# A change to a kernel

A Trainium2 kernel in Tile. Each change is traced through the code before it is run; then its result is given, and at the end why.

## The inputs

From the reference program:

~~~python
kernel_name = 'mk_adaln_ffn_d1_seqx_r4_1ecc4f'
~~~

The reference program's inputs, by name, type and shape:

~~~text
x: float32 [8, 256, 1024]
itok_B_2_6: int32 [8]
L0_cond_W_gate: float32 [2752, 1024]
L0_cond_W_up: float32 [2752, 1024]
L0_cond_W_down: float32 [1024, 2752]
L0_cond_A_gate: float32 [1, 16, 16, 1024]
L0_cond_B_gate: float32 [1, 16, 2752, 16]
L0_cond_A_up: float32 [1, 16, 16, 1024]
L0_cond_B_up: float32 [1, 16, 2752, 16]
L0_cond_A_down: float32 [1, 16, 16, 2752]
L0_cond_B_down: float32 [1, 16, 1024, 16]
L0_ffn_W_gate: float32 [1024, 8]
L0_ffn_b_gate: float32 [8]
L0_ffn_W_e: float32 [8, 1024, 1024]
L0_ffn_b_e: float32 [8, 1024]
~~~

## The kernel

This version passes the check below. Parts that the changes do not touch are left out, as marked.

~~~python
from contextlib import ExitStack
import concourse.bass as bass
import concourse.tile as tile
from concourse import mybir
from concourse.masks import make_identity
from concourse._compat import with_exitstack
F32 = mybir.dt.float32
I32 = mybir.dt.int32
BF16 = mybir.dt.bfloat16
F16 = mybir.dt.float16
AF = mybir.ActivationFunctionType
ALU = mybir.AluOpType
AX = mybir.AxisListType
P = 128
PSUM = bass.MemoryType.PSUM
B, S, H, F = 8, 256, 1024, 2752
R, RANK = 16, 16
E, TOP_K = 8, 2
T = B * S
KC = H // P
TH = T // 2
NB = 512
NTH = TH // P
FC = F // P
TAIL = FC
TW = F - FC * P
GROUPS = [[FC - 1, TAIL]] + [list(range(c, c + 4)) for c in range(0, FC - 1, 4)]
GW = [sum(TW if c == TAIL else P for c in g) for g in GROUPS]
C_OFF, C_MASK = 0, 2
C_TAIL = C_MASK + 2
C_TRI = C_TAIL + 4
C_IOTA = C_TRI + E * E
C_TOK = C_IOTA + P
C_BASE = C_TOK + T // P
C_END = C_BASE + E
C_THR = C_END + E
C_ROW = C_THR + T // P
C_SPARE = C_ROW + 1
NJ = 5
NPOS = E * NJ
C_ALL = C_SPARE + NPOS + 1
SPARE = (NJ + 1) * P
ROOM = NJ * P
NOV = max((TOP_K * T - k * ROOM) // P + k for k in range(TOP_K, TOP_K * T // ROOM + 1))
WB = KC // 2 * NB
FAR = 1 << 13
HALF = P // 2
@with_exitstack
def tile_lora_glu_then_moe(ctx: ExitStack, tc: tile.TileContext, a: dict, out: bass.AP):
    nc = tc.nc
    const = ctx.enter_context(tc.tile_pool(name="const", bufs=1))
    dramp = ctx.enter_context(tc.tile_pool(name="rows", bufs=1, space=bass.MemoryType.DRAM))
    xp = ctx.enter_context(tc.tile_pool(name="x", bufs=1))
    c0 = ctx.enter_context(ExitStack())
    wp = c0.enter_context(tc.tile_pool(name="w", bufs=2))
    up = c0.enter_context(tc.tile_pool(name="u", bufs=2))
    lp = c0.enter_context(tc.tile_pool(name="lora", bufs=1))
    lp2 = c0.enter_context(tc.tile_pool(name="lora2", bufs=1))
    actp = c0.enter_context(tc.tile_pool(name="act", bufs=2))
    condp = c0.enter_context(tc.tile_pool(name="cond", bufs=1))
    psp = ctx.enter_context(tc.tile_pool(name="ps", bufs=8, space=PSUM))
    def psum(name):
        return psp.tile([P, NB], F32, tag="ps", name=name)
    add, sub = ALU.add, ALU.subtract
    def vop(dst, x, y, op):
        nc.vector.tensor_tensor(dst, x, y, op)
    def pop(dst, x, y, op):
        nc.gpsimd.tensor_tensor(dst, x, y, op)
    xt = {}
    def load_x(h, eng, blocks):
        for kh, q in blocks:
            xt[h, kh, q] = xp.tile([P, KC // 2, NB], F32, tag=f"x{kh}{q}", name=f"x{h}_{kh}{q}")
            eng.dma_start(
                xt[h, kh, q].rearrange("p k t -> p (k t)"), a["xq"][h * 4 + kh * 2 + q]
            )
    def sums_x(h):
        t1, t2, t3 = (
            xp.tile([P, KC // 2, NB], F32, tag=f"xt{i}", name=f"xt{h}_{i}") for i in (1, 2, 3)
        )
        b11, b12, b21, b22 = (xt[h, kh, q] for kh, q in ((0, 0), (0, 1), (1, 0), (1, 1)))
        vop(t1, b12, b11, sub)
        vop(t2, b22, t1, sub)
        vop(t3, b22, b12, sub)
        xt[h, "ops"] = (b11, b21, b22, t1, t2, t3)
        return b12, b21, t2
    def last_sum_x(h, s):
        b12, b21, t2 = s
        vop(b12, b21, t2, sub)
        xt[h, "ops"] += (b12,)
    gu_w, d_w = {}, {}
    def sums_w(kind, raw, n, name):
        a11, a12, a22, a21 = (raw[:, i, :n] for i in range(4))
        s2, s3, s4 = (
            wp.tile([P, 2 * P if kind == "d" else NB], F32, tag=f"{kind}s{i}", name=f"{name}_s{i}", bufs=1)[:, :n]
            for i in (2, 3, 4)
        )
        pop(s3, a11, a21, sub)
        pop(a21, a21, a22, add)
        pop(s2, a21, a11, sub)
        pop(s4, a12, s2, sub)
        return a11, a12, a22, a21, s2, s3, s4
    def load_gu(h, c):
        raw = wp.tile([P, 4, NB], F32, tag="gu", name=f"wgu{h}_{c}")
        if c == TAIL:
            nc.sync.dma_start(
                raw.rearrange("p i n -> p (i n)")[:, : KC * P], a["W_tail"]
            )
            gu_w[h, c] = raw
            return
        nc.sync.dma_start(raw.rearrange("p i n -> p (i n)"), a["W_gu"][c])
        gu_w[h, c] = sums_w("gu", raw, NB, f"wgu{h}_{c}")
    def load_d(h, g, i):
        n = len(GROUPS[g]) // 2 * P
        raw = wp.tile([P, 4, 2 * P], F32, tag="d", name=f"wd{h}_{g}_{i}")
        nc.sync.dma_start(
            raw.rearrange("p i n -> p (i n)")[:, : 4 * n], a[f"W_d{g}"][i]
        )
        raw = raw.rearrange("p i n -> p (i n)")[:, : 4 * n].rearrange("p (i n) -> p i n", n=n)
        d_w[h, g, i] = sums_w("d", raw, n, f"wd{h}_{g}_{i}")
    idx = const.tile([P, 2], I32, name="idx")
    nc.scalar.dma_start(idx, a["idx"])
    ctab = const.tile([P, C_ALL], F32, name="ctab")
# ... lines 123 to 126 left out
    utri = const.tile([P, P], BF16, name="utri")
    nc.scalar.dma_start(utri, a["utri"])
    comb = const.tile([P, P], F32, name="comb")
    nc.scalar.dma_start(comb, a["comb"])
    wgate = const.tile([P, KC * E + 32 - E], F32, name="wgate")
    nc.scalar.dma_start(wgate, a["W_router"])
    bgate = const.tile([P, E], F32, name="bgate")
    nc.scalar.dma_start(bgate, a["b_router"].partition_broadcast(P))
    ident = const.tile([P, P], F32, name="ident")
    make_identity(nc, ident)
    ones = const.tile([P, P], BF16, name="ones")
    nc.vector.memset(ones, 1.0)
    cond_rows = dramp.tile([T, H], F32, name="cond_rows")
    idf = const.tile([P, 2], F32, name="idf")
    wrap = const.tile([P, 2], F32, name="wrap")
# ... lines 142 to 145 left out
    rowf = const.tile([P, 2, 2], F32, name="rowf")
    rowi = const.tile([P, 2, 2], I32, name="rowi")
# ... lines 148 to 153 left out
    def gather(dst, table, row):
        return nc.gpsimd.indirect_dma_start(
            out=dst,
            out_offset=None,
            in_=table,
            in_offset=bass.IndirectOffsetOnAxis(ap=row, axis=0),
        )
    def masked(dst, src):
        nc.vector.tensor_tensor(
            dst.rearrange("p (b s) -> p b s", s=S),
            src.rearrange("p (b s) -> p b s", s=S),
            ctab[:, C_MASK : C_MASK + 2].unsqueeze(2).to_broadcast([P, 2, S]),
            ALU.mult,
        )
    lora = {}
    def load_lora_gu(h):
        lora[h, "raw"] = lp.tile([P, H], F32, tag="raw", name=f"raw_gu{h}")
        gather(lora[h, "raw"], a["A_gu"], rows["gu", h])
    def load_lora_d(h):
        lora[h, "bd"] = lp2.tile([P, H], F32, tag="bd", name=f"bd{h}")
        gather(lora[h, "bd"], a["B_d"], rows["d", h])
    def load_lora_group(h, g):
        w = GW[g]
        t = lp.tile([P, NB], F32, tag="bgu", name=f"bgu{h}_{g}", bufs=2)[:, :w]
        gather(t, a[f"B_gu{g}"], rows["gu", h])
        lora[h, "bgu", g] = t
        t = lp.tile([P, NB], F32, tag="ad", name=f"ad{h}_{g}")[:, :w]
        gather(t, a[f"A_d{g}"], rows["d", h])
        lora[h, "ad", g] = t
    def lora_aT(h):
        raw = lora[h, "raw"]
        aT = lora[h, "aT"] = lp.tile([P, KC, P], F32, tag="aT", name=f"aT{h}")
        for k0 in range(0, KC, 4):
            ps = psum(f"ps_aT{h}_{k0}")
            for k in range(4):
                nc.tensor.transpose(
                    ps[:, k * P : (k + 1) * P], raw[:, (k0 + k) * P : (k0 + k + 1) * P], ident
                )
            nc.scalar.copy(aT[:, k0 : k0 + 4, :].rearrange("p k r -> p (k r)"), ps)
    def lora_t(h):
# ... lines 194 to 205 left out
        lora[h, "t"] = lp.tile([P, NB], F32, tag="t", name=f"t{h}")
        masked(lora[h, "t"], ps)
    def lora_rows(banks, w, t):
        for q in range(4):
            strip = slice(32 * q, 32 * q + 32)
            nc.tensor.matmul(
                banks[q],
                w[q][strip, :],
                t[strip, :],
                start=False,
                stop=True,
                skip_group_check=True,
            )
    def products(name, A, X, n, between=None):
        def prod(label, ai, xi, bank=None, stop=True):
            ps = psum(f"ps_{name}{label}") if bank is None else bank
            for j in range(n):
                nc.tensor.matmul(
                    ps,
                    A(ai, j),
                    X(xi, j),
                    start=(j == 0 and bank is None),
                    stop=(j == n - 1 and stop),
                    skip_group_check=True,
                )
            return ps
        p1 = prod("1", 0, 0, stop=False)
        u2 = up.tile([P, NB], F32, tag="u2", name=f"u2_{name}")
        nc.scalar.copy(u2, p1)
        p5 = prod("5", 3, 3, stop=False)
        if between is not None:
            between()
        p6 = prod("6", 4, 4)
        vop(u2, p6, u2, add)
        p7 = prod("7", 5, 5)
        u3 = up.tile([P, NB], F32, tag="u3", name=f"u3_{name}")
        vop(u3, p7, u2, add)
        vop(u2, p5, u2, add)
        prod("2", 1, 1, bank=p1, stop=False)
        p4 = prod("4", 2, 6, stop=False)
        p3 = prod("3", 6, 2, stop=False)
        return p1, p3, p4, p5, u3, u2
    acts = {}
    def act_tile(h, c, q):
        acts[h, c, q] = actp.tile([P, NB], F32, tag=f"a{q}", name=f"a{h}_{c}_{q}", bufs=6)
        return acts[h, c, q]
    def gate(sg, g):
        nc.scalar.activation(sg, g, AF.Sigmoid)
        vop(sg, g, sg, ALU.mult)
    def gate_up(h, g, c, between=None):
        bgu = lora[h, "bgu", g]
        at = GROUPS[g].index(c) * P
        t = lora[h, "t"] if (h, "t") in lora else None
        if c == TAIL:
            return gate_up_tail(h, g, bgu[:, at : at + TW])
        A, X = gu_w.pop((h, c)), xt[h, "ops"]
        X = lambda i, j: xt[h, "ops"][i][:, j, :]
        p1, p3, p4, p5, u3, u4 = products(
            f"gu{h}_{c}", lambda i, j: A[i][:, j * P : (j + 1) * P], X, KC // 2, between
        )
        lora_rows((p1, p3, p4, p5), [bgu[:, at : at + P]] * 4, lora[h, "t"])
        for q, (lo, hi) in enumerate((((None, p1), (p4, u3)), ((p3, u4), (p5, u3)))):
            sg = up.tile([P, NB], F32, tag=f"sg{q}", name=f"sg{h}_{c}_{q}")
            if q == 0:
                gate(sg, p1)
                c21 = up.tile([P, NB], F32, tag="c21", name=f"c21_{h}_{c}", bufs=1)
                vop(c21, p4, u3, add)
                vop(act_tile(h, c, q), c21, sg, ALU.mult)
            else:
                vop(u4, p3, u4, add)
                vop(u3, p5, u3, add)
                gate(sg, u4)
                vop(act_tile(h, c, q), u3, sg, ALU.mult)
    def gate_up_tail(h, g, bgu):
        w = gu_w.pop((h, TAIL)).rearrange("p i n -> p (i n)")
        for q in range(2):
            b = lp2.tile([P, 2, TW], F32, tag="btail", name=f"btail{h}_{q}")
            for m in range(2):
                col = C_TAIL + 2 * m + q
                nc.vector.tensor_scalar(b[:, m, :], bgu, ctab[:, col : col + 1], None, ALU.mult)
            ps = psum(f"ps_tail{h}_{q}")
            for k in range(KC):
# ... lines 288 to 297 left out
            sg = up.tile([P, NB], F32, tag=f"sg{q}", name=f"sgt{h}_{q}")
            gate(sg[:TW], ps[:TW])
            u = up.tile([P, NB], F32, tag="u3", name=f"ut{h}_{q}")
            nc.scalar.copy(u[:TW], ps[TW:])
            t = act_tile(h, TAIL, q)
            nc.gpsimd.memset(t[TW:], 0.0)
            vop(t[:TW], u[:TW], sg[:TW], ALU.mult)
    sums_a = {}
    def act_sums(h, g, j):
        n = len(GROUPS[g]) // 2
        ca, cb = GROUPS[g][j], GROUPS[g][j + n]
        b11, b12, b21, b22 = acts[h, ca, 0], acts[h, ca, 1], acts[h, cb, 0], acts[h, cb, 1]
        t1, t2, t3, t4 = (
            actp.tile([P, NB], F32, tag=f"at{i}", name=f"at{h}_{g}_{j}_{i}") for i in range(4)
        )
        vop(t1, b12, b11, sub)
        vop(t2, b22, t1, sub)
        vop(t3, b22, b12, sub)
        vop(t4, b21, t2, sub)
        sums_a[h, g, j] = (b11, b21, b22, t1, t2, t3, t4)
    def lora_adT(h, g):
        raw, chunks = lora[h, "ad", g], GROUPS[g]
        aT = lora[h, "adT", g] = lp2.tile([P, 4, 64], F32, tag="adT", name=f"adT{h}_{g}")
        ps = psum(f"ps_adT{h}_{g}").rearrange("p (j r) -> p j r", r=P)
        full = len(chunks) - (chunks[-1] == TAIL)
        for j, c in enumerate(chunks):
            w = TW if c == TAIL else P
            nc.tensor.transpose(ps[:w, j, :], raw[:, j * P : j * P + w], ident)
        nc.scalar.copy(aT[:, :full, :], ps[:, :full, :64])
        if full < len(chunks):
            nc.gpsimd.memset(aT[TW:, full, :], 0.0)
            nc.scalar.copy(aT[:TW, full, :], ps[:TW, full, :64])
    def lora_td(h, g):
# ... lines 331 to 343 left out
        if g == 0:
            lora[h, "td"] = lp.tile([P, NB], F32, tag="td", name=f"td{h}")
            nc.vector.tensor_copy(lora[h, "td"], ps)
        else:
            vop(lora[h, "td"], ps, lora[h, "td"], add)
    def lora_td_all(h):
        ps = psum(f"ps_tds{h}")
        nc.tensor.matmul(ps, comb, lora[h, "td"], start=True, stop=True)
        masked(lora[h, "td"], ps)
    cond = {}
    def down(h, g, i, between=None):
        n, last = len(GROUPS[g]) // 2, g == len(GROUPS) - 1
        A = d_w.pop((h, g, i))
        p1, p3, p4, p5, u3, u4 = products(
            f"d{h}_{g}_{i}",
            lambda ai, j: A[ai][:, j * P : (j + 1) * P],
            lambda xi, j: sums_a[h, g, j][xi],
            n,
            between,
        )
        if g == 0:
            for o in range(2):
                for q in range(2):
                    cond[h, 2 * i + o, q] = condp.tile(
                        [P, NB], F32, tag=f"cond{2 * i + o}_{q}", name=f"cond{h}_{2 * i + o}_{q}"
                    )
        d11, d12, d21, d22 = (cond[h, 2 * i + o, q] for o in range(2) for q in range(2))
        if last:
            bd, td = lora[h, "bd"], lora[h, "td"]
            lo, hi = (bd[:, (2 * i + o) * P : (2 * i + o + 1) * P] for o in range(2))
            lora_rows((p1, p3, p4, p5), (lo, lo, hi, hi), td)
        if g == 0:
            nc.scalar.copy(d11, p1)
            vop(d12, p3, u4, add)
            vop(d21, p4, u3, add)
            vop(d22, p5, u3, add)
            return
        vop(d11, p1, d11, add)
        for d, u in ((d12, u4), (d21, u3), (d22, u3)):
            pop(d, d, u, add)
        for d, ps in ((d12, p3), (d21, p4), (d22, p5)):
            vop(d, ps, d, add)
    sel = const.tile([P, 2, NTH, E], BF16, name="sel")
    def router_part(h, i):
        ps = psum(f"ps_route{h}_{i}")
        for q in range(4):
            c = 2 * i + q // 2
            nc.tensor.matmul(
                ps[32 * q : 32 * q + 32, :], wgate[:, c * E : c * E + 32], cond[h, c, q % 2], start=True, stop=True
            )
        if i == 0:
            lora[h, "lgT"] = up.tile([P, NB], F32, tag="c21", name=f"lgT{h}", bufs=1)
            nc.vector.tensor_copy(lora[h, "lgT"], ps)
        else:
            vop(lora[h, "lgT"], ps, lora[h, "lgT"], add)
    def router(h):
        ps = psum(f"ps_logit{h}")
        for c in range(4):
            nc.tensor.transpose(
                ps[:, c * P : (c + 1) * P], lora[h, "lgT"][:, c * P : (c + 1) * P], ident
            )
        parts = ps.rearrange("p (c m q e) -> p q c m e", m=2, q=2, e=32)
        lg = const.tile([P, 2, 4, E], F32, tag="lg", name=f"lg{h}")
        nc.vector.tensor_tensor(
            lg,
            parts[:, :, :, 0, :E],
            bgate.unsqueeze(1).unsqueeze(1).to_broadcast([P, 2, 4, E]),
            add,
        )
        nc.vector.tensor_tensor(lg, parts[:, :, :, 1, :E], lg, add)
        lg = lg.rearrange("p q c e -> p (q c) e")
        full = [P, NTH, E, E]
        own = lg.unsqueeze(3).to_broadcast(full)
        other = lg.unsqueeze(2).to_broadcast(full)
        beats, ties = (
            up.tile([P, NB], F32, tag=tag, name=f"{tag}cmp{h}").rearrange(
                "p (t e j) -> p t e j", e=E, j=E
            )
            for tag in ("u2", "u3")
        )
        tri = ctab[:, C_TRI:C_IOTA].rearrange("p (e j) -> p e j", j=E)
        nc.vector.tensor_tensor(beats, other, own, ALU.is_gt)
        nc.vector.tensor_tensor(ties, other, own, ALU.is_equal)
        nc.vector.tensor_tensor(ties, ties, tri.unsqueeze(1).to_broadcast(full), ALU.mult)
        nc.vector.tensor_tensor(beats, beats, ties, ALU.add)
        rank = const.tile([P, NTH, E], F32, tag="rank", name=f"rank{h}")
        nc.vector.tensor_reduce(rank, beats, AX.X, ALU.add)
        nc.vector.tensor_scalar(sel[:, h], rank, float(TOP_K), 1.0, ALU.is_lt, ALU.mult)
    cnt = const.tile([P, 2, E], F32, name="cnt")
    base1 = const.tile([P, E], F32, name="base1")
    NK = TOP_K * NTH
    def behind(ins, others):
        for o in others:
            tc.add_manual_dep(
                ins.ins,
                o.ins.name,
                mybir.DependencyInfo(mybir.DependencyClass.NoSync, mybir.DependencyReason.DATA),
                reason="this goes first",
            )
    def small(shape, name, dt=F32, tag=None):
        return const.tile(shape, dt, tag=tag or name, name=name)
    def lower_higher(pos):
        slot = small([P, TOP_K, NTH], "slot")
        both = small([P, NTH], "both")
        nc.vector.tensor_reduce(slot[:, 1, :], pos, AX.X, ALU.max)
        nc.vector.tensor_reduce(both, pos, AX.X, ALU.add)
        vop(slot[:, 0, :], both, slot[:, 1, :], sub)
        return slot.rearrange("p k t -> p (k t)")
    def tokens(h, slot, n, tile_tags, lanes, pool=up):
        def onehot(tag, name):
            return pool.tile([P, 2 * NB], F16, tag=tag, name=name, bufs=2)
        tilei = small([P, NK], "tilei", I32)
        tilef = small([P, NK], "tilef")
        lane = small([P, NK], "lane")
        nc.vector.tensor_copy(tilei, slot)
        nc.vector.tensor_scalar(tilei, tilei, 7, None, ALU.arith_shift_right)
        nc.vector.tensor_copy(tilef, tilei)
        nc.vector.scalar_tensor_tensor(lane, tilef, -float(P), slot, ALU.mult, add)
        tile1, tok1 = (
            onehot(tag, f"{nm}{h}_{n}")[:, : NK * n].rearrange("p (k t) -> p k t", t=n)
            for nm, tag in zip(("tile1", "tok1"), tile_tags)
        )
        iota = ctab[:, C_IOTA : C_IOTA + P]
        nc.vector.tensor_tensor(
            tile1,
            tilef.unsqueeze(2).to_broadcast([P, NK, n]),
            iota[:, :n].unsqueeze(1).to_broadcast([P, NK, n]),
            ALU.is_equal,
        )
        number = ctab[:, C_TOK + h * NTH : C_TOK + (h + 1) * NTH]
        pop(
            tok1.rearrange("p (k t) n -> p k t n", k=TOP_K),
            tile1.rearrange("p (k t) n -> p k t n", k=TOP_K),
            number.unsqueeze(1).unsqueeze(3).to_broadcast([P, TOP_K, NTH, n]),
            ALU.mult,
        )
        lane1 = {}
        for c in range(0, NK, 8):
            lane1[c] = onehot(lanes[c // 8], f"lane{h}_{n}_{c}").rearrange(
                "p (k t) -> p k t", t=P
            )
            nc.vector.tensor_tensor(
                lane1[c],
                lane[:, c : c + 8].unsqueeze(2).to_broadcast([P, 8, P]),
                iota.unsqueeze(1).to_broadcast([P, 8, P]),
                ALU.is_equal,
            )
        def product(first=()):
            bank = psum(f"ps_token{h}_{n}")[:, :n]
            for k in range(NK):
                ins = nc.tensor.matmul(
                    bank,
                    lane1[k // 8 * 8][:, k % 8, :],
                    tok1[:, k, :],
                    start=(k == 0),
                    stop=(k == NK - 1),
                )
                if k == 0:
                    behind(ins, first)
            return bank, ins
        return product
    token0 = const.tile([P, NPOS], F32, name="token0")
    gidx = const.tile([P, NPOS], I32, name="gidx")
    sidx = const.tile([P, NPOS], I32, name="sidx")
    parts = const.tile([P, 4], I32, name="parts")
    gidx0, sidx0, gidx1, sidx1 = (parts[:, i : i + 1] for i in range(4))
    cnti = const.tile([P, E + 1], I32, name="cnti")
    def indices(g, s, token, spare):
        n = token.shape[-1]
        nc.vector.tensor_scalar(g, token, -1.0, 0.0, add, ALU.max)
        empty = small([P, NPOS], "empty")[:, :n]
        nc.vector.scalar_tensor_tensor(empty, token, 1.0, spare, ALU.is_lt, ALU.mult)
        return nc.vector.scalar_tensor_tensor(s, token, -1.0, empty, add, add)
    def places(h, first=()):
        s2 = sel[:, h].rearrange("p t e -> p (t e)")
        ps = psum(f"ps_place{h}")[:, : NTH * E]
        ins = nc.tensor.matmul(ps, utri, s2, start=True, stop=False, skip_group_check=True)
        behind(ins, first)
        for d in range(1, NTH):
            nc.tensor.matmul(
# ... lines 524 to 529 left out
            )
        slots = small([P, NTH, E], "lg")
        base = base1 if h else ctab[:, C_BASE : C_BASE + E]
        vop(
            slots,
# ... lines 535 to 539 left out
    def route(h, first=(), middle=()):
        slots = places(h, first)
        pc = psum(f"ps_count{h}")[:, :E]
        for t in range(NTH):
            last = nc.tensor.matmul(pc, ones, sel[:, h, t, :], start=(t == 0), stop=(t == NTH - 1))
        for part in middle:
            last = part([last])
        full = [P, NTH, E]
        end = ctab[:, C_END : C_END + E]
        pos = small(full, "rank")
        vop(pos, slots, end.unsqueeze(1).to_broadcast(full), ALU.is_ge)
        nc.vector.scalar_tensor_tensor(pos, pos, float(FAR), slots, ALU.mult, add)
        vop(pos, pos, sel[:, h], ALU.mult)
        slot = lower_higher(pos)
        spare = ctab[:, C_SPARE : C_SPARE + NPOS + 1]
        if h == 0:
            vop(base1, pc, ctab[:, C_BASE : C_BASE + E], add)
            nc.vector.tensor_copy(cnt[:, 0], pc)
            nc.vector.tensor_scalar(
                cnti[:, E:], cnt[:, 0, :1], float(P), 1.0, ALU.is_lt, ALU.mult
            )
            product = tokens(h, slot, NPOS, ("sg0", "sg1"), ("sg0", "sg1"))
            def rest():
                nc.vector.tensor_copy(token0, product()[0])
                indices(gidx0, sidx0, token0[:, :1], spare[:, :1])
            return rest
        bank, last = tokens(h, slot, NPOS, ("u3", "u3"), ("u2", "u2"))([last])
        token = small([P, NPOS], "token")
        vop(token, bank, token0, add)
        ins = indices(gidx, sidx, token, spare[:, :NPOS])
        ins2 = nc.vector.tensor_tensor(cnt[:, 1], pc, cnt[:, 0], add)
        behind(ins2, [ins])
        nc.vector.tensor_copy(cnti[:, :E], cnt[:, 1])
        second = small([P, 1], "second")
        behind(nc.vector.tensor_copy(second, bank[:, :1]), [ins2])
        indices(gidx1, sidx1, second, spare[:, NPOS:])
        return last
    def rows_part(h, i, first=()):
        for t in range(0, NTH, 2):
            ps = psum(f"ps_row{h}_{i}_{t}")
            for u in range(2):
                for o in range(2):
                    ins = nc.tensor.transpose(
                        ps[:, (2 * u + o) * P : (2 * u + o + 1) * P],
                        cond[h, 2 * i + o, t // 4][:, (t % 4 + u) * P : (t % 4 + u + 1) * P],
                        ident,
                    )
                    if t + u + o == 0:
                        behind(ins, first)
            tag = f"{'a' if h else 'sg'}{t // 2 % 2}"
            bufs = 6 if h else 2
            row = (actp if h else up).tile(
                [P, 2, 2 * P], F32, tag=tag, name=f"row{h}_{i}_{t}", bufs=bufs
            )
            nc.scalar.copy(row.rearrange("p u c -> p (u c)"), ps)
            t0 = h * TH + t * P
            nc.sync.dma_start(
                cond_rows[t0 : t0 + 2 * P, 2 * i * P : (2 * i + 2) * P].rearrange(
                    "(u p) c -> p u c", p=P
                ),
                row,
            )
        return ins
    W, WS, bias = {}, {}, {}
    W[0] = None
    def load_e(e):
        m = e % 2
        if m == 0 and W[0] is None:
            W[0] = {
                (kh, nh): xp.tile([P, WB], F32, tag=f"x{kh}{nh}", name=f"we_{kh}{nh}")
# ... lines 610 to 612 left out
            WS[0] = [xp.tile([P, WB], F32, tag=f"xt{i}", name=f"ws_{i}") for i in (1, 2, 3)]
# ... lines 614 to 616 left out
        ]
    def sums_e(e, which, first=()):
        b11, b12, b21, b22 = (W[e % 2][kh, nh] for kh in range(2) for nh in range(2))
        t = WS[e % 2]
        for i in which:
            x, y = ((b12, b11), (b22, t[0]), (b22, b12), (b21, t[1]))[i]
            behind(nc.vector.tensor_tensor(t[i], x, y, sub), first)
    lo, hi = slice(0, HALF), slice(HALF, P)
    adds, earlier = [], []
    issued = []
    def indirect(dst, src, col):
        return nc.gpsimd.indirect_dma_start(
            out=dst,
            out_offset=None,
            in_=src,
            in_offset=bass.IndirectOffsetOnAxis(ap=col, axis=0),
        )
    def relu(dst, src):
        nc.scalar.activation(dst, src, AF.Relu, scale=1.0 / TOP_K)
    def rows_transposed(g, gT, st, i):
        for k0 in range(0, KC, 4):
            ps = psum(f"ps_g{i}_{k0}")
            for k in range(4):
                nc.tensor.transpose(
                    ps[:, k * P : (k + 1) * P], g[:, (k0 + k) * P : (k0 + k + 1) * P], ident
                )
            nc.scalar.copy(gT[:, k0 : k0 + 4, :].rearrange("p k t -> p (k t)"), ps)
        if st is None:
            return gT
        a11, a12, a21, a22 = (
            gT[:, kh * 4 : kh * 4 + 4, rows] for rows in (lo, hi) for kh in range(2)
        )
        s1, s2, s3, s4 = (st[:, i] for i in range(4))
        vop(s1, a21, a22, add)
        vop(s2, s1, a11, sub)
        vop(s3, a11, a21, sub)
        issued.append(nc.vector.tensor_tensor(s4, a12, s2, sub))
        return a11, a12, a22, s1, s2, s3, s4
    def strassen(i, A, blocks, t, b1, b0, new, first=()):
        a11, a12, a22, s1, s2, s3, s4 = A
        b11, b12, b21, b22 = (blocks[kh, nh] for kh in range(2) for nh in range(2))
        t1, t2, t3, t4 = t
        px, py, pz, pw = (psum(f"ps_{n}{i}") for n in "xyzw")
        one = [(px[lo], a11, b11, k, k == 0, True) for k in range(4)]
        one += [(py[lo], s4, b22, k, k == 0, k == 3) for k in range(4)]
        one += [(pz[lo], s3, t3, k, k == 0, k == 1) for k in (0, 1)]
        one += [(px[lo], a12, b21, k, False, k == 3) for k in range(4)]
        two = [(py[hi], s1, t1, k, k == 0, k == 3) for k in range(4)]
        two += [(pz[hi], s2, t2, k, k == 0, k == 3) for k in range(4)]
        two += [(pw[hi], s3, t3, k, k == 2, k == 3) for k in (2, 3)]
        two += [(px[hi], a22, t4, k, k == 0, k == 3) for k in range(4)]
        u, v, y = new("u"), new("v"), new("y")
        for n, pair in enumerate(zip(one, two)):
            for dst, w, x, k, start, stop in pair:
                ins = nc.tensor.matmul(
                    dst,
                    w[:, k, :],
                    x[:, k * NB : (k + 1) * NB],
                    start=start,
                    stop=stop,
                    skip_group_check=True,
                )
                if n == 0:
                    behind(ins, first)
            if n == 3:
                vop(u[lo], px[lo], b1[lo], add)
        vop(u[lo], pz[hi], u[lo], add)
        vop(v[lo], py[hi], u[lo], add)
        vop(u[lo], pz[lo], u[lo], add)
        vop(v[hi], pw[hi], u[lo], add)
        z1 = new("z1")
        vop(z1, py, v, add)
        relu(y[:, NB:], z1)
        z0 = new("z0")
        vop(z0, px, b0, add)
        vop(z0[hi], z0[hi], v[hi], add)
        relu(y[:, :NB], z0)
        return y
    def sum_bias(dst, b, first=()):
        b0, b1 = b[:, :NB], b[:, NB:]
        behind(nc.vector.tensor_copy(dst[lo], b0[lo]), first)
        behind(nc.vector.tensor_tensor(dst[hi], b0[hi], b1[hi], sub), first)
    def add_rows(y, n, col):
        added = nc.gpsimd.indirect_dma_start(
            out=out,
            out_offset=bass.IndirectOffsetOnAxis(ap=col[:n], axis=0),
            in_=y[:n],
            in_offset=None,
            compute_op=ALU.add,
        )
        for w in earlier:
            tc.add_manual_dep(
                added.ins,
                w.ins.name,
                mybir.DependencyInfo(mybir.DependencyClass.Sync, mybir.DependencyReason.DATA),
                reason="the output's rows",
            )
        for w in adds:
            tc.declare_no_dep(added.ins, w.ins, reason="other tokens of the same expert")
        behind(added, issued)
        return added
    pre = {}
    def pre_loads():
        rows = wp.tile([P, 4, NB], F32, tag="gu", name="pre_rows").rearrange("p i n -> p (i n)")
        pre["g"], pre["gT"] = rows[:, :H], rows[:, H:].rearrange("p (k t) -> p k t", t=P)
        pre["b"] = lp.tile([P, H], F32, tag="raw", name="pre_b")
        indirect(pre["g"], cond_rows[:TH, :], gidx0)
        nc.scalar.dma_start(pre["b"], a["b_e"][:1, :].partition_broadcast(P))
    def pre_sums():
        pre["b0"] = up.tile([P, NB], F32, tag="sg0", name="pre_b0")
        sum_bias(pre["b0"], pre["b"])
    def pre_rows():
        t4 = wp.tile([P, 4, NB], F32, tag="gu", name="pre_t4").rearrange("p i n -> p (i n)")
        WS[0].append(t4)
        sums_e(0, (3,))
        st = lp.tile([P, 4, KC // 2, HALF], F32, tag="aT", name="pre_s")
        pre["A"] = rows_transposed(pre["g"], pre["gT"], st, "pre")
        issued.clear()
    def pre_tile(first):
        tags = {"u": ("bgu", 2), "v": ("bgu", 2), "z1": ("ad", 1), "z0": ("t", 1)}
        def new(kind):
            if kind == "y":
                return pre["g"]
            tag, bufs = tags[kind]
            return lp.tile([P, NB], F32, tag=tag, name=f"pre_{kind}", bufs=bufs)
        y = strassen("pre", pre["A"], W[0], WS[0], pre["b"][:, NB:], pre["b0"], new, first)
        return add_rows(y, P, sidx0)
    load_lora_gu(0)
    NG, NI = len(GROUPS), KC // 2
    x_sums = {}
    for h in range(2):
        done = set()
        def group_loads(g):
            if g < NG and (h, "bgu", g) not in lora:
                load_lora_group(h, g)
        def one_gate_up(g, c, between=None):
            if c in done or c == TAIL:
                return
            done.add(c)
            if (h, c) not in gu_w:
                load_gu(h, c)
            gate_up(h, g, c, between)
        def begin():
            if h == 0:
                lora_aT(h)
            lora_t(h)
            load_gu(h, TAIL)
            gate_up_tail(h, 0, lora[h, "bgu", 0][:, P : P + TW])
            last_sum_x(h, x_sums[h])
            if h == 1:
                finish(0)
        def finish(h):
            router_part(h, NI - 1)
            router(h)
            rows_part(h, NI - 1)
        for g, chunks in enumerate(GROUPS):
            group_loads(g)
# ... lines 774 to 786 left out
            for j in range(len(chunks) // 2):
                act_sums(h, g, j)
            last = g == NG - 1
            if h == 0 and g == 1:
                earlier[:] = [
                    tc.keep_in_program_order(nc.gpsimd.dma_start(o, x))
                    for o, x in ((out[:T, :], a["x"]), (out[T:, :], a["x"][:SPARE, :]))
                ]
                load_lora_gu(1)
            if h == 0 and last:
                load_x(1, nc.gpsimd, ((0, 0), (0, 1), (1, 1), (1, 0)))
            for i in range(NI):
                load_d(h, g, i)
                def between():
                    if i == 0:
                        lora_td_all(h)
                    else:
                        router_part(h, i - 1)
                        if h == 0:
                            rows_part(h, i - 1)
                down(h, g, i, between if last else None)
                if h == 1 and g == 1:
                    if i == 0:
                        tokens0 = route(0)
                    elif i == 2:
                        tokens0()
                if h == 1 and last:
                    if i == 0:
                        load_e(0)
                        pre_loads()
                        sums_e(0, (0,))
                        pre_sums()
                    elif i == 1:
                        sums_e(0, (2, 1))
                    elif i == 2:
                        pre_rows()
                if h == 0 and last and i == 1:
                    lora_aT(1)
                    x_sums[1] = sums_x(1)
                if h == 0 and last and i == 2:
                    load_gu(1, GROUPS[0][0])
            if h == 0 and last:
                load_lora_d(1)
    router_part(1, NI - 1)
    router(1)
    last = rows_part(1, 0, [rows_part(1, NI - 1)])
    last = route(1, [last], [lambda first, i=i: rows_part(1, i, first) for i in (1, 2)])
    adds.append(pre_tile([last]))
    c0.close()
    wep = ctx.enter_context(tc.tile_pool(name="we", bufs=1))
    gp = ctx.enter_context(tc.tile_pool(name="gathered", bufs=3))
    pools = (gp, wep)
    braw = [pools[m].tile([P, H], F32, name=f"b{m}", bufs=1) for m in range(2)]
    bsum = [pools[m].tile([P, NB], F32, name=f"bsum{m}", bufs=1) for m in range(2)]
    W[1] = {
        (kh, nh): wep.tile([P, WB], F32, name=f"we1_{kh}{nh}") for nh in range(2) for kh in range(2)
    }
    WS[0][3] = gp.tile([P, WB], F32, name="ws_4", bufs=1)
    WS[1] = [wep.tile([P, WB], F32, name=f"ws1_{i}") for i in range(4)]
    def load_bias(e):
        nc.sync.dma_start(braw[e % 2], a["b_e"][e : e + 1, :].partition_broadcast(P))
    gathered = {}
    def load_rows(i, col):
        gathered[i] = gp.tile([P, H], F32, tag="g", name=f"g{i}")
        issued.append(indirect(gathered[i], cond_rows, col))
    def transposed(i, sums=True):
        gT = gp.tile([P, KC, P], F32, tag="gT", name=f"gT{i}")
        st = None
        if sums:
            st = gp.tile([P, 4, KC // 2, HALF], F32, tag="s", name=f"s{i}", bufs=3)
        return gT, rows_transposed(gathered.pop(i), gT, st, i)
    def out_tile(name):
        return gp.tile([P, H], F32, tag="y", name=f"y{name}", bufs=2)
    def whole(i, A, m):
        def new(kind):
            if kind == "y":
                return out_tile(i)
            return gp.tile([P, NB], F32, tag=kind[0], name=f"{kind}_{i}", bufs=2)
        return strassen(i, A, W[m], WS[m], braw[m][:, NB:], bsum[m], new)
    def plain(i, gT, m, parts):
        n, cols = P // parts, H // max(parts, 2)
        y = out_tile(f"{i}_{parts}")
        for half in range(2 if parts == 1 else 1):
            strips = [(half, slice(0, P))] if parts == 1 else [
                (j, slice(j * n, (j + 1) * n)) for j in range(parts)
            ]
            ps = psum(f"ps_e{i}_{parts}_{half}")
            for k in range(KC):
                for j, lanes in strips:
                    nh, c = divmod(j * cols, NB)
                    c += k % 4 * NB
                    nc.tensor.matmul(
                        ps[lanes, :cols],
                        gT[:, k, :n],
                        W[m][k // 4, nh][:, c : c + cols],
                        start=(k == 0),
                        stop=(k == KC - 1),
                    )
            z = gp.tile([P, NB], F32, tag="z", name=f"z{i}_{parts}_{half}", bufs=2)
            for j, lanes in strips:
                at = j * cols
                vop(z[lanes, :cols], ps[lanes, :cols], braw[m][lanes, at : at + cols], add)
                relu(y[:n, at : at + cols], z[lanes, :cols])
        return y
    def value(table, i):
        return nc.values_load(
            table[:1, i : i + 1], skip_runtime_bounds_check_because="worked out on VectorE"
        )
    def empty_tile(i, col):
        y = out_tile(f"{i}_none")
        nc.vector.memset(y[: HALF // 2], 0.0)
        return add_rows(y, HALF // 2, col)
    def one_tile(i, n, at, gT, A):
        m, col = i // NJ % 2, columns(i)[1]
        done = []
        with tc.If(n > at + HALF) as full:
            done.append(add_rows(whole(i, A, m), P, col))
        if at < 0:
            with full.Else():
                done.append(empty_tile(i, col))
            return done
        with full.Else():
            with tc.If(n > at + HALF // 2) as half:
                done.append(add_rows(plain(i, gT, m, 2), HALF, col))
            with half.Else():
                with tc.If(n > at) as some:
                    done.append(add_rows(plain(i, gT, m, 4), HALF // 2, col))
                with some.Else():
                    done.append(empty_tile(i, col))
        return done
    def columns(i):
        if i == NJ - 1:
            return gidx1, sidx1
        c = i + 1 if i < NJ else i
        return gidx[:, c : c + 1], sidx[:, c : c + 1]
    AHEAD = 4
    for i in range(3):
        load_rows(i, columns(i)[0])
    load_bias(0)
    first = list(issued)
    sums_e(0, (3,), first)
    ready = {i: transposed(i) for i in range(2)}
    sum_bias(bsum[0], braw[0], issued)
    for e in range(E):
        n = value(cnti, e)
        for j in range(NJ):
            i = e * NJ + j
            if i == 0:
                load_rows(3, columns(3)[0])
            if i + AHEAD < NPOS:
                load_rows(i + AHEAD, columns(i + AHEAD)[0])
            if i == NJ - 1:
                tile_done = one_tile(i, value(cnti, E), -HALF, *ready.pop(i))
            else:
                tile_done = one_tile(i, n, (j + (e == 0)) * P, *ready.pop(i))
            adds += tile_done
            issued.clear()
            if e + 1 < E:
                if j == 0:
                    for ins in load_e(e + 1):
                        if e == 0:
                            for row in first:
                                tc.add_manual_dep(
# ... lines 950 to 953 left out
                                    ),
                                    reason="rows first",
                                )
                    load_bias(e + 1)
                else:
                    sums_e(e + 1, ((), (0, 2), (1, 3), (), ())[j], tile_done)
            for k in ((i + 2,), (i + 2,), (i + 2, i + 3), (), (i + 2,))[j]:
                if k < NPOS:
                    ready[k] = transposed(k)
            if e + 1 < E and j == 3:
                sum_bias(bsum[(e + 1) % 2], braw[(e + 1) % 2], tile_done)
        earlier[:] = adds
        adds.clear()
    NTT = T // P
    op = ctx.enter_context(tc.tile_pool(name="over", bufs=1))
    def osmall(shape, name, dt=F32):
        return op.tile(shape, dt, tag=name, name=name)
    over = osmall([P, E, NTT], "over")
    ins = nc.vector.tensor_tensor(
        over,
        cnt[:, 1].unsqueeze(2).to_broadcast([P, E, NTT]),
        ctab[:, C_THR : C_THR + NTT].unsqueeze(1).to_broadcast([P, E, NTT]),
        ALU.is_gt,
    )
    behind(ins, earlier)
    ntile = osmall([P, E], "ntile")
    nc.vector.tensor_reduce(ntile, over, AX.X, add)
    novf = osmall([P, 1], "novf")
    nc.vector.tensor_reduce(novf, ntile, AX.X, add)
    nov = const.tile([P, 1], I32, name="nov")
    nc.vector.tensor_copy(nov, novf)
    nover = value(nov, 0)
    with tc.If(nover > 0):
        before = osmall([P, E, E], "before")
# ... lines 988 to 1000 left out
        )
        token = osmall([P, NPOS], "token")[:, :NOV]
        for h in range(2):
            full = [P, NTH, E]
# ... lines 1005 to 1011 left out
            nc.vector.scalar_tensor_tensor(pos, pos, float(FAR), sel[:, h], add, ALU.mult)
            bank = tokens(h, lower_higher(pos), NOV, ("u", "u"), ("v", "v"), gp)()[0]
            if h == 0:
                nc.vector.tensor_copy(token, bank)
            else:
                vop(token, bank, token, add)
        ogidx, osidx, owidx = (osmall([P, NOV], n, I32) for n in ("ogidx", "osidx", "owidx"))
        spare = ctab[:, C_SPARE + NPOS : C_SPARE + NPOS + 1]
        indices(ogidx, osidx, token, spare.to_broadcast([P, NOV]))
        past = osmall([P, NOV, E - 1], "past")
        nc.vector.tensor_tensor(
# ... lines 1023 to 1032 left out
        with ExitStack() as nested:
            for t in range(NOV):
                if t:
                    nested.enter_context(tc.If(nover > t))
                col = owidx[:, t : t + 1]
                for (kh, nh), dst in W[0].items():
                    indirect(dst, a[f"W_e{kh}{nh}"], col)
                indirect(braw[0], a["b_e128"], col)
                load_rows(NPOS + t, ogidx[:, t : t + 1])
                y = plain(NPOS + t, transposed(NPOS + t, False)[0], 0, 1)
                earlier[:] = [add_rows(y, P, osidx[:, t : t + 1])]
                issued.clear()
def kernel(
# ... lines 1046 to 1049 left out
):
# ... lines 1051 to 1053 left out
    def rows_of_A(m):
        return np.asarray(m)[0].reshape(R * RANK, -1)
    def rows_of_B(m):
        return np.asarray(m)[0].transpose(0, 2, 1).reshape(R * RANK, -1)
# ... lines 1058 to 1061 left out
    ctab[:, C_OFF + 1] = p % RANK
    ctab[:, C_MASK : C_MASK + 2] = 0.5 * ((p // RANK)[:, None] % 2 == np.arange(2))
    ctab[:, C_TAIL : C_TAIL + 4] = strip[:, None] == np.arange(4)
    ctab[:, C_TRI:C_IOTA] = (np.arange(E)[None, :] < np.arange(E)[:, None]).reshape(-1)
    ctab[:, C_IOTA:C_TOK] = p
    ctab[:, C_TOK:C_BASE] = (np.arange(T) + 1).reshape(-1, P).T
# ... lines 1068 to 1070 left out
    ctab[:, C_ROW] = p
    region = np.append(np.arange(NPOS) % NJ, NJ)
    ctab[:, C_SPARE:] = T + 1 + p[:, None] + region * P
    batch = (strip % 2) * 2 + (p // RANK) % 2
    batch = np.stack([batch, batch + 4], axis=1)
    def blocks(m, rows, cols):
        m = m[rows]
        return m.reshape(-1, P, m.shape[1])[:, :, cols].transpose(1, 0, 2).reshape(P, -1)
# ... lines 1079 to 1087 left out
    router = np.zeros((P, KC * E + 32 - E), np.float32)
    router[:, : KC * E] = blocks(np.asarray(L0_ffn_W_gate), slice(0, H), slice(0, E))
    K0, K1 = slice(0, H // 2), slice(H // 2, H)
    ins = {
# ... lines 1092 to 1094 left out
        "xq": np.stack(
            [
                blocks(xT, k, slice(t0, t0 + NB))
                for h in range(2)
                for k in (K0, K1)
# ... lines 1100 to 1104 left out
        "W_gu": np.stack(
            [
                np.concatenate(
                    [
                        blocks(w, k, slice(c * P, (c + 1) * P))
                        for w, k in ((WgT, K0), (WgT, K1), (WuT, K1), (WuT, K0))
                    ],
# ... lines 1112 to 1115 left out
        ),
        "W_tail": blocks(
            np.concatenate([WgT[:, FC * P :], WuT[:, FC * P :]], axis=1), slice(0, H), slice(0, P)
        ),
        "W_router": router,
        "b_router": np.asarray(L0_ffn_b_gate),
        "comb": (p[:, None] % 64 == p[None, :] % 64).astype(np.float32),
        "utri": (p[:, None] < p[None, :]).astype(mybir.dt.np(BF16)),
    }
    w = np.asarray(L0_ffn_W_e).reshape(E, 2, KC // 2, P, 2, NB).transpose(1, 4, 0, 3, 2, 5)
# ... lines 1126 to 1130 left out
    for g, chunks in enumerate(GROUPS):
# ... lines 1132 to 1139 left out
        ins[f"W_d{g}"] = np.stack(
            [
                np.concatenate(
                    [
                        blocks(WdT, f, slice((2 * i + o) * P, (2 * i + o + 1) * P))
                        for o, f in ((0, fa), (0, fb), (1, fb), (1, fa))
                    ],
# ... lines 1147 to 1153 left out
    for name, v in ins.items():
        v = np.ascontiguousarray(v)
        arrays[f"in_{name}"] = v
        aps[name] = nc.dram_tensor(
            f"in_{name}", v.shape, mybir.dt.from_np(v.dtype), kind="ExternalInput"
        ).ap()
    out = nc.dram_tensor("out", (T + SPARE, H), F32, kind="ExternalOutput").ap()
# ... lines 1161 to 1165 left out
~~~

## The check

Each version is built for the chip and then run in the instruction-level simulator with its race detector on. The run must end, and the outputs must be finite and agree with the reference within bounds. A version can fail by a data race, a semaphore race, a deadlock, NaN or inf, wrong values, a read of memory that it has not written, or a refusal by the build. The simulator fills memory that was never written with NaN and refuses most reads of bytes that still belong to an earlier tile. Tile gives a tile its slot at its first write; tiles of one tag take their slots in the order in which the code first writes them, while other ready work may be reordered; a deadlock over slots is found when the kernel is built.

## Change 1, to the kernel above

~~~diff
--- before.py
+++ after.py
@@ -563,17 +563,20 @@
                 nc.vector.tensor_copy(token0, product()[0])
                 indices(gidx0, sidx0, token0[:, :1], spare[:, :1])
             return rest
-        bank, last = tokens(h, slot, NPOS, ("u3", "u3"), ("u2", "u2"))([last])
-        token = small([P, NPOS], "token")
-        vop(token, bank, token0, add)
-        ins = indices(gidx, sidx, token, spare[:, :NPOS])
-        ins2 = nc.vector.tensor_tensor(cnt[:, 1], pc, cnt[:, 0], add)
-        behind(ins2, [ins])
-        nc.vector.tensor_copy(cnti[:, :E], cnt[:, 1])
-        second = small([P, 1], "second")
-        behind(nc.vector.tensor_copy(second, bank[:, :1]), [ins2])
-        indices(gidx1, sidx1, second, spare[:, NPOS:])
-        return last
+        product = tokens(h, slot, NPOS, ("u3", "u3"), ("u2", "u2"))
+        def rest(first):
+            bank, last = product(first)
+            token = small([P, NPOS], "token")
+            vop(token, bank, token0, add)
+            ins = indices(gidx, sidx, token, spare[:, :NPOS])
+            ins2 = nc.vector.tensor_tensor(cnt[:, 1], pc, cnt[:, 0], add)
+            behind(ins2, [ins])
+            nc.vector.tensor_copy(cnti[:, :E], cnt[:, 1])
+            second = small([P, 1], "second")
+            behind(nc.vector.tensor_copy(second, bank[:, :1]), [ins2])
+            indices(gidx1, sidx1, second, spare[:, NPOS:])
+            return last
+        return last, rest
     def rows_part(h, i, first=()):
         for t in range(0, NTH, 2):
             ps = psum(f"ps_row{h}_{i}_{t}")
@@ -652,7 +655,7 @@
         vop(s3, a11, a21, sub)
         issued.append(nc.vector.tensor_tensor(s4, a12, s2, sub))
         return a11, a12, a22, s1, s2, s3, s4
-    def strassen(i, A, blocks, t, b1, b0, new, first=()):
+    def strassen(i, A, blocks, t, b1, b0, new, first=(), between=None):
         a11, a12, a22, s1, s2, s3, s4 = A
         b11, b12, b21, b22 = (blocks[kh, nh] for kh in range(2) for nh in range(2))
         t1, t2, t3, t4 = t
@@ -676,8 +679,10 @@
                     stop=stop,
                     skip_group_check=True,
                 )
-                if n == 0:
+                if n in (0, 8):
                     behind(ins, first)
+            if n == 7 and between is not None:
+                first = [between([ins])]
             if n == 3:
                 vop(u[lo], px[lo], b1[lo], add)
         vop(u[lo], pz[hi], u[lo], add)
@@ -704,6 +709,8 @@
             in_offset=None,
             compute_op=ALU.add,
         )
+        return ordered(added)
+    def ordered(added):
         for w in earlier:
             tc.add_manual_dep(
                 added.ins,
@@ -732,14 +739,16 @@
         st = lp.tile([P, 4, KC // 2, HALF], F32, tag="aT", name="pre_s")
         pre["A"] = rows_transposed(pre["g"], pre["gT"], st, "pre")
         issued.clear()
-    def pre_tile(first):
+    def pre_tile(first, between):
         tags = {"u": ("bgu", 2), "v": ("bgu", 2), "z1": ("ad", 1), "z0": ("t", 1)}
         def new(kind):
             if kind == "y":
                 return pre["g"]
             tag, bufs = tags[kind]
             return lp.tile([P, NB], F32, tag=tag, name=f"pre_{kind}", bufs=bufs)
-        y = strassen("pre", pre["A"], W[0], WS[0], pre["b"][:, NB:], pre["b0"], new, first)
+        y = strassen(
+            "pre", pre["A"], W[0], WS[0], pre["b"][:, NB:], pre["b0"], new, first, between
+        )
         return add_rows(y, P, sidx0)
     load_lora_gu(0)
     NG, NI = len(GROUPS), KC // 2
@@ -830,8 +839,8 @@
     router_part(1, NI - 1)
     router(1)
     last = rows_part(1, 0, [rows_part(1, NI - 1)])
-    last = route(1, [last], [lambda first, i=i: rows_part(1, i, first) for i in (1, 2)])
-    adds.append(pre_tile([last]))
+    last, rest = route(1, [last], [lambda first, i=i: rows_part(1, i, first) for i in (1, 2)])
+    adds.append(pre_tile([last], rest))
     c0.close()
     wep = ctx.enter_context(tc.tile_pool(name="we", bufs=1))
     gp = ctx.enter_context(tc.tile_pool(name="gathered", bufs=3))
@@ -892,10 +901,9 @@
         return nc.values_load(
             table[:1, i : i + 1], skip_runtime_bounds_check_because="worked out on VectorE"
         )
-    def empty_tile(i, col):
-        y = out_tile(f"{i}_none")
-        nc.vector.memset(y[: HALF // 2], 0.0)
-        return add_rows(y, HALF // 2, col)
+    def empty_tile(i):
+        at = T + (i + 1 if i < NJ else i % NJ) * P
+        return ordered(nc.gpsimd.dma_start(out[at : at + P, :P], ident))
     def one_tile(i, n, at, gT, A):
         m, col = i // NJ % 2, columns(i)[1]
         done = []
@@ -903,7 +911,7 @@
             done.append(add_rows(whole(i, A, m), P, col))
         if at < 0:
             with full.Else():
-                done.append(empty_tile(i, col))
+                done.append(empty_tile(i))
             return done
         with full.Else():
             with tc.If(n > at + HALF // 2) as half:
@@ -912,7 +920,7 @@
                 with tc.If(n > at) as some:
                     done.append(add_rows(plain(i, gT, m, 4), HALF // 2, col))
                 with some.Else():
-                    done.append(empty_tile(i, col))
+                    done.append(empty_tile(i))
         return done
     def columns(i):
         if i == NJ - 1:
~~~

### Trace

1. The diff, hunk by hunk.
- `route(1)`: the token product and everything after it move into `rest(first)`. `route` now returns `last, rest`. Touched, among others: banks `ps_token1_40` and `ps_count1`, const tiles `token`, `token0`, `empty`, `gidx`, `sidx`, `parts` (`gidx1`, `sidx1`), `cnti`, `cnt`, `second`, and the one-hot tiles in tags `u3` and `u2`.
- `strassen`: new argument `between`, called after pair n = 7. `behind` is applied at n = 0 and n = 8.
- `add_rows` is split; its dependency part becomes `ordered(added)`.
- `pre_tile` passes `between` on, and the call site unpacks two values.
- `empty_tile(i)`: a plain GpSimd DMA of `ident` into `out[at : at + P, :P]`, in place of a memset and an indirect add of zeros. Two call sites change.

2. Names and return values. For h = 0, `route` still returns a no-argument `rest`, and `tokens0()` calls it that way. For h = 1, `last` returned is the last transpose of `rows_part(1, 2)`, since `for part in middle: last = part([last])`. Inside `rest`, `bank, last = product(first)` makes its own local `last`. It captures `pc`, `spare` and `product`, all bound before the call. `rest` returns the last token matmul, which `first = [between([ins])]` wraps in a list, as `behind` needs. The names resolve.

3. Where does `between` fall? `one` has 4 + 4 + 2 + 4 = 14 entries and `two` also has 4 + 4 + 2 + 4 = 14.
- n = 0: `px[lo]` and `py[hi]`, both behind the last row transpose.
- n = 3: `px[lo]` k = 3, then `vop(u[lo], px[lo], b1[lo], add)`.
- n = 7: `py[lo]` k = 3 and `pz[hi]` k = 3; then the 16 token matmuls, the first behind the `pz[hi]` matmul.
- n = 8: `pz[lo]` with s3 and t3, k = 0, and `pw[hi]` k = 2, both behind the last token matmul.
- n = 13: the last `px[lo]` and `px[hi]`.
The edges run n = 7, token 0 to token 15, n = 8. They point forward only. For `whole`, `between` is None and `first` is empty, so n = 8 adds nothing.

4. Can the interruption break accumulation? `px[lo]` is left open at n = 3 and resumed at n = 10, with token matmuls between. The Trainium skill's PSUM page says that a first matmul clears written bits only in its own bank and quadrants. The token product writes `psum(f"ps_token{h}_{n}")`, its own tile padded to a bank, so the bits of `px`, `py` and `pz` stay. `pz[lo]` starts at n = 8 in quadrants 0 and 1, whereas `pz[hi]` finished at n = 7 in quadrants 2 and 3. The sums hold.

5. Are there enough banks? `pc` is now held longer, because `nc.vector.tensor_tensor(cnt[:, 1], pc, cnt[:, 0], add)` runs inside `rest`. First writes now go: place, count, eight row banks, `px`, `py`, `pz`, token, `pw`. The row banks are freed by `nc.scalar.copy(row..., ps)`, which waits for nothing in `rest`. At the widest, `pc`, `px`, `py`, `pz`, token and `pw` are live: six of eight. Slots come from a free pool, so a long-lived `pc` does not block the seven others.

6. Could the engines wait on each other? The token product needs `lane1` from VectorE and `tok1` from GpSimd. Both are written in `tokens(...)`, called before `pre_tile`, and need `slot`, which comes from `places`. None needs a `strassen` result. At n = 10 the PE must wait for VectorE's read of `px[lo]`; that read needs only n = 0 to 3 and `b1`. The vector work in `rest` needs the token bank, which needs n = 7. Neither path needs n = 8 or later. No cycle appears.

7. One-hot tiles: could a slot be reused early? Tags `u3` and `u2` with `bufs=2` hold `tile1`, `tok1` and the two `lane1` tiles; NK = 16, and 16 × 40 = 640 fits in 1024. `pre_tile` takes its tiles from `lp` tags `bgu`, `ad`, `t` and from `pre["g"]`; `pre_b0` is in `sg0`. Nothing takes `u2` or `u3` before the product. `c0.close()` stands after `pre_tile`, and `rest` has run inside it. The last reads are traced before the pools close.

8. Are the indices written before use? `load_rows(i, columns(i)[0])` and `value(cnti, e)` come after `pre_tile`, so `gidx`, `sidx`, `gidx1` and `cnti` have their writes traced first. `add_rows(y, P, sidx0)` uses `sidx0`, from `route(0)`. `token0` is also from `tokens0()`, called at i = 2. No read is moved ahead of its writer.

9. Is the new DMA legal and in bounds? `ident` is F32 [128, 128] in `const`, filled by `make_identity`, never rewritten in the printed lines. `out[at : at + P, :P]` is F32 [128, 128] in DRAM: no cast, no PSUM. SPARE is 6 × 128 = 768. For i = 0, `at` = T + 128; for i = 4, T + 640, ending at T + 768, exactly the end of `out`; for i = 5, T + 0; for i = 39, T + 512. In bounds, and never within the T real rows.

10. Does that plain write meet another add in the same rows? `sidx` of an empty lane is `token - 1 + spare` = T + p + 128 × region.
- `pre_tile` uses `sidx0`: region 0.
- i = 0..3 use column i + 1: regions 1..4, where `at` is T + 128 × (i + 1).
- i = 4 uses `spare[:, NPOS:]`: region 5, where `at` is T + 640.
- i = 5..39 use region i % 5, as `at` does.
So each empty tile writes only its own position's region. Tiles of one expert have distinct regions, which makes `tc.declare_no_dep` harmless. `full`, `half`, `some` and their Else blocks exclude one another, so one position writes once.

11. Across experts region 0 is shared by `pre_tile` and i = 5, 10 and so on. `ordered` keeps the `DependencyClass.Sync` edge to every entry of `earlier`, and `earlier[:] = adds` runs after each expert; the new DMA is returned into `done` and so into `adds`. The first expert's `earlier` is the two copies that fill `out`. Overflow tiles also use region 5, and chain on `earlier`. The DMA page warns that an accumulate loses a neighbouring write of the same bytes; the full semaphore wait it asks for is this Sync edge.

12. Does an empty tile change a result? Before, it added zeros; now it puts 0s and 1s in spare rows. Those rows already took sums from empty lanes, so real outputs cannot depend on them. The lines returning the output are partly left out. The values stay finite.

13. What went with the removal? The memset and its `y` slot vanish together; the other branches still allocate `y` for their own add. `sidx` loses one reader. `behind(added, issued)` survives in `ordered`.

14. Weighing. No certain fault appears. The riskiest new access is the plain DMA into `out[at : at + P, :P]` beside unordered indirect adds of the same expert; `region = np.append(np.arange(NPOS) % NJ, NJ)` matching `at` closes it. Second is the token product within open accumulations, closed by its own bank. What remains is how the builder and race detector treat a plain write beside indirect adds. The forecast is a pass.

Verdict before the run: it passes the check (chance of passing: 83 in 100).

### Result

The version passed the check. It also gave the right result on a Trainium2 chip.

## Why change 1 passed

A near version failed with a data race:

~~~text
RaceCondition: Single-core race (core 0)
WRITE(out) without proper synchronization with prior op WRITE(out) that updates DMASW5_49 to 96, but this WRITE only waited on DMASW5_49 >= 80. Both are SDMA packets (numbered per (queue, engine) ring, over the whole run, in the order their producers registered them): prior is packet #45 on SWDGE queue 0 (qPoolDynamic) engine 12; current is packets on SWDGE queue 0 (qPoolDynamic) engines 0,1,2,3,4,5,6,7,8,9,10,11,12,13,14,15 (#48 on engine 0): same ring (engine 12), but no packet from #45 up to (not including) #48 carries DMB or WB, and a bit on the later packet itself orders nothing before it [cut]
[cut]
~~~

From that version to this one:

~~~diff
--- before.py
+++ after.py
@@ -903,5 +903,5 @@
         )
     def empty_tile(i):
-        at = T + i % NJ * P
+        at = T + (i + 1 if i < NJ else i % NJ) * P
         return ordered(nc.gpsimd.dma_start(out[at : at + P, :P], ident))
     def one_tile(i, n, at, gT, A):
~~~

The easiest place to break is the new plain write `out[at : at + P, :P]`. It runs beside adds of the same expert that `tc.declare_no_dep(added.ins, w.ins, reason="other tokens of the same expert")` leaves unordered. That is sound only if their rows are disjoint. Empty lanes add to the rows of `region = np.append(np.arange(NPOS) % NJ, NJ)`. Tiles 0 to 3 take column `c = i + 1`, so regions 1 to 4. Tile 4 takes `sidx1`, region 5. `pre_tile` takes `sidx0`, region 0. `at = T + (i + 1 if i < NJ else i % NJ) * P` gives 1 to 5 for i = 0 to 4 and i % 5 later, so each empty tile writes only its own region.

The near version's `i % NJ` gave 0 to 4 for the first five tiles. An empty tile 0 then wrote the rows of `pre_tile`'s empty lanes, and an empty tile i of 1 to 4 those of tile i - 1. The message reports one WRITE(out) that waited for DMASW5_49 >= 80 where 96 was needed. It does not name the pair; by the code it can only be one of these neighbours, since the other writes of the same rows are ordered through `earlier`. The deciding rule is in the message, that the same ring orders nothing here, and in the Trainium skill's DMA page: an accumulate beside another write of the same bytes needs the earlier DMA's semaphore. The near version on a chip: not run.

The trace in hindsight. The forecast was right. Step 10 decided it: it worked out the region of `sidx` for `pre_tile`, for tiles 0 to 3, for tile 4 and for the rest, and matched each to `at`. Step 11 closed the sharing across experts through `earlier`. The recounted numbers hold: 14 pairs, 16 token matmuls, 640 columns, six live banks, and `at` ending at T + 768. The simulator's pass settles the doubt left in step 14 about plain writes beside indirect adds, and the bank and ordering doubts of steps 5 and 6 for the build. Step 5's free-pool claim rests on the allocator, and step 7 on the printed tag users only.

To carry over. When an indirect add is replaced by a plain write at a computed address, and adds of one group are declared independent, compute for the first, special and later tiles which rows each touches, and check that the new address equals the tile's own region.
